# A change to a kernel

A Trainium2 kernel in Tile for eight cores. Each change is traced through the code before it is run; then its result is given, and at the end why.

## The inputs

From the reference program:

~~~python
kernel_name = 'mk_decoder_preln_d1_seqx_r8_2ab441'
~~~

The reference program's inputs, by name, type and shape, before any split over the cores:

~~~text
x: bfloat16 [4, 256, 128]
ctx_1024: bfloat16 [4, 256, 128]
L0_attn_W_qkv: bfloat16 [3072, 128]
L0_attn_b_qkv: bfloat16 [3072]
L0_attn_W_o: bfloat16 [128, 1024]
L0_attn_b_o: bfloat16 [128]
L0_xattn_Wq: bfloat16 [128, 128]
L0_xattn_bq: bfloat16 [128]
L0_xattn_Wk: bfloat16 [128, 128]
L0_xattn_bk: bfloat16 [128]
L0_xattn_Wv: bfloat16 [128, 128]
L0_xattn_bv: bfloat16 [128]
L0_xattn_Wo: bfloat16 [128, 128]
L0_xattn_bo: bfloat16 [128]
L0_ffn_Wr: bfloat16 [128, 8]
L0_ffn_br: bfloat16 [8]
L0_ffn_W1: bfloat16 [8, 128, 512]
L0_ffn_b1: bfloat16 [8, 512]
L0_ffn_W2: bfloat16 [8, 512, 128]
L0_ffn_b2: bfloat16 [8, 128]
~~~

## The kernel

This version passes the check below.

~~~python
import concourse.tile as tile, concourse.bass as bass
from concourse import mybir
from concourse.replica_groups import get_cc_xor_peer_info
BF = mybir.dt.bfloat16
F32 = mybir.dt.float32
A = mybir.ActivationFunctionType
AX = mybir.AxisListType
ALU = mybir.AluOpType
EPS_RMS = 1.1920929e-07
EPS_LN = 1e-05
ET = mybir.EngineType
def input_shard_spec():
    return {
        "x": (("core_a", "core_b"), None, None),
        "ctx_1024": (("core_a", "core_b"), None, None),
        "L0_attn_W_qkv": ("hbm", None),
        "L0_attn_b_qkv": ("hbm",),
        "L0_attn_W_o": (None, "hbm"),
    }
def kernel(tc, ins, outs):
    nc = tc.nc
    out = outs[0]
    G = [list(range(8))]
    PE, DVE, ACT, POOL, SP = nc.tensor, nc.vector, nc.scalar, nc.gpsimd, nc.sync
    with tc.sbuf_pool(name="sb", bufs=1) as sb, tc.psum_pool(name="pp", bufs=7) as pp, tc.psum_pool(name="pw", bufs=1) as pw, \
            tc.manual_schedule(engines={ET.PE, ET.DVE, ET.Activation, ET.Pool, ET.SP}):
        def S(name, shape, dt=BF):
            return sb.tile(shape, dt, name=name)
        def bank():
            return pp.tile([128, 512], F32, name="bank")
        def bankb():
            return pp.tile([128, 1024], BF, name="bankb", tag="bank")
        def row(ap):
            return ap.rearrange("(o n) -> o n", o=1)
        def col(ap):
            return ap.rearrange("(p o) -> p o", o=1)
        xt = S("xt", [128, 2, 128])
        wqkv = S("wqkv", [128, 4, 3, 128])
        bq4 = S("bq4", [4, 128, 3])
        bqr = S("bqr", [1, 1536])
        ctx = S("ctx", [128, 2, 128])
        wo = S("wo", [128, 4, 128])
        xw = {n: S("x" + n, [128, 128]) for n in ("Wk", "Wv", "Wq", "Wo")}
        xbc = {n: S("x" + n, [128, 1]) for n in ("bq", "bk", "bv")}
        xbo = S("xbo", [1, 128])
        xo = S("xo", [128, 128])
        bo = S("bo", [128, 128])
        wr = S("wr", [128, 8])
        br = S("br", [1, 8])
        b1c = S("b1c", [128, 128])
        b2r = S("b2r", [1, 8, 128])
        w1 = S("w1", [128, 8, 512])
        w2 = S("w2", [128, 8, 4, 128])
        SP.dma_start(out=xt[:], in_=ins["x"][0].rearrange("(b p) d -> p b d", p=128))
        SP.dma_start(out=wqkv[:], in_=ins["L0_attn_W_qkv"].rearrange("(g p c) d -> p g c d", p=128, c=3))
        ACT.dma_start(out=bq4[:], in_=ins["L0_attn_b_qkv"].rearrange("(g p c) -> g p c", p=128, c=3))
        ACT.preload_act_table_set("natural_log_exp_and_others")
        SP.dma_start(out=ctx[:], in_=ins["ctx_1024"][0].rearrange("(b p) d -> p b d", p=128))
        SP.dma_start(out=xw["Wk"][:], in_=ins["L0_xattn_Wk"][:, :])
        SP.dma_start(out=bqr[:], in_=row(ins["L0_attn_b_qkv"]))
        SP.dma_start(out=xbc["bk"][:], in_=col(ins["L0_xattn_bk"]))
        SP.dma_start(out=wo[:], in_=ins["L0_attn_W_o"].rearrange("o (g p) -> o g p", p=128))
        SP.dma_start(out=xw["Wv"][:], in_=ins["L0_xattn_Wv"][:, :])
        SP.dma_start(out=b1c[:, 0:32].rearrange("p (e c) -> p e c", c=4), in_=ins["L0_ffn_b1"].rearrange("e (p c) -> p e c", c=4))
        pid = SP.partition_id()
        SP.dma_start(out=xo[:], in_=ins["x"][0, bass.ds(pid % 2 * 128, 128), :])
        SP.dma_start(out=bo[:], in_=ins["L0_attn_b_o"][:].partition_broadcast(128))
        SP.dma_start(out=xbc["bv"][:], in_=col(ins["L0_xattn_bv"]))
        SP.dma_start(out=xbo[:], in_=row(ins["L0_xattn_bo"]))
        SP.dma_start(out=xw["Wo"][:], in_=ins["L0_xattn_Wo"][:, :])
        SP.dma_start(out=xw["Wq"][:], in_=ins["L0_xattn_Wq"][:, :])
        SP.dma_start(out=xbc["bq"][:], in_=col(ins["L0_xattn_bq"]))
        SP.dma_start(out=b2r[:], in_=ins["L0_ffn_b2"].rearrange("(o e) h -> o e h", o=1))
        SP.dma_start(out=wr[:], in_=ins["L0_ffn_Wr"][:, :])
        SP.dma_start(out=br[:], in_=row(ins["L0_ffn_br"]))
        zb = S("zb", [128, 512])
        DVE.memset(zb[:], 0.0)
        scratch = pw.tile([128, 512], F32, name="scratch")
        def warm(n, cols=512):
            for _ in range(n):
                PE.matmul(scratch[:, 0:cols], lhsT=zb[:, 0:128], rhs=zb[:, 0:cols], start=True, stop=True)
        mk0 = S("mk0", [128, 2, 256])
        DVE.memset(mk0[:], 0.0)
        epsr = S("epsr", [128, 2], F32)
        POOL.memset(epsr[:, 0:1], EPS_RMS * EPS_LN)
        POOL.memset(epsr[:, 1:2], EPS_LN)
        idf = S("idf", [128, 128], F32)
        POOL.memset(idf[:], 0.0)
        POOL.affine_select(out=idf[:], in_=idf[:], compare_op=ALU.not_equal, fill=1.0, base=0, pattern=[[-1, 128]], channel_multiplier=1)
        idb = S("idb", [128, 128])
        POOL.affine_select(out=mk0[:, :, 0:128], in_=mk0[:, :, 0:128], compare_op=ALU.is_ge, fill=-1.0e30, base=0, pattern=[[0, 2], [1, 128]], channel_multiplier=-1)
        ones = S("ones", [1, 128])
        DVE.memset(ones[:], 1.0)
        onesf = S("onesf", [1, 128], F32)
        DVE.memset(onesf[:], 1.0)
        V9 = S("V9", [128, 2, 16, 9])
        DVE.memset(V9[:, :, :, 8:9], 1.0)
        DVE.tensor_copy(idb[:], idf[:])
        pidv = DVE.partition_id()
        POOL.dma_start(out=w1[:], in_=ins["L0_ffn_W1"].rearrange("e d h -> d e h"))
        POOL.dma_start(out=w2[:], in_=ins["L0_ffn_W2"].rearrange("e (p c) d -> p e c d", c=4))
        hm = S("hm", [128, 16], F32)
        POOL.memset(b1c[:, 32:128], 0.0)
        POOL.memset(hm[:], 1.0)
        POOL.affine_select(out=hm[:], in_=hm[:], compare_op=ALU.is_ge, fill=0.0, base=0, pattern=[[-8, 16]], channel_multiplier=1)
        POOL.affine_select(out=hm[:], in_=hm[:], compare_op=ALU.is_ge, fill=0.0, base=7, pattern=[[8, 16]], channel_multiplier=-1)
        hm4 = S("hm4", [128, 4], F32)
        bkf = S("bkf", [128, 1], F32)
        bqxf = S("bqxf", [128, 1], F32)
        POOL.tensor_copy(bkf[:], xbc["bk"][:])
        xb = S("xb", [128, 128], F32)
        POOL.tensor_add(xb[:], xo[:], bo[:])
        Wof = S("Wof", [128, 128], F32)
        wrf = S("wrf", [128, 8], F32)
        brf = S("brf", [1, 8], F32)
        POOL.tensor_copy(Wof[:], xw["Wo"][:])
        POOL.tensor_copy(bqxf[:], xbc["bq"][:])
        POOL.tensor_copy(wrf[:], wr[:])
        POOL.tensor_copy(brf[:], br[:])
        def rstd(mv, name, rms):
            r = S(name, list(mv.shape[:-1]) + [1], F32)
            ACT.activation(r[:], mv[..., 1:2], A.Ln, bias=epsr[:, 0:1] if rms else epsr[:, 1:2], scale=(1.0 + EPS_RMS) if rms else 1.0)
            ACT.activation(r[:], r[:], A.Exp, scale=-0.5)
            return r
        warm(2)
        st = S("st", [128, 2, 6], F32)
        mv = S("mv", [128, 2, 2], F32)
        for b in range(2):
            DVE.bn_stats(st[:, b, :], xt[:, b, :])
        for b in range(2):
            DVE.bn_aggr(mv[:, b, :], st[:, b, :])
        rs = rstd(mv, "rs", True)
        nt = S("nt", [128, 2, 128])
        for b in range(2):
            DVE.tensor_scalar(nt[:, b, :], xt[:, b, :], mv[:, b, 0:1], rs[:, b, :], op0=ALU.subtract, op1=ALU.mult)
        UH = [(0, 2), (1, 3), (4, 6), (5, 7), (0, 2, 4, 6), (1, 3, 5, 7)]
        UN = [256, 256, 256, 256, 128, 128]
        St = [None] * 6
        def smask(u):
            St[u] = bank()
            rhs = mk0[:].rearrange("p a b -> p (a b)") if u < 4 else mk0[:, 0:1, 0:128].to_broadcast([128, 4, 128])
            PE.matmul(St[u][:], lhsT=idb[:], rhs=rhs, start=True, stop=False)
        WT = [S(f"WT{c}", [128, 4, 128]) for c in range(3)]
        def wtrans(c):
            p = bankb()
            for g in range(4):
                PE.transpose(p[:, g * 128 : (g + 1) * 128], wqkv[:, g, c, :], idb[:])
            return p
        def flat(t):
            return t[:].rearrange("p a b -> p (a b)")
        qkp = {}
        qkT = {(c, i): S(f"qkT{c}{i}", [128, 2, 256]) for c in range(2) for i in range(2)}
        def qkfill(c, i):
            qkp[c, i] = bank()
            PE.matmul(qkp[c, i][:], lhsT=bq4[:, :, c], rhs=idb[0:4, 2 * i : 2 * i + 2].unsqueeze(2).to_broadcast([4, 2, 256]), start=True, stop=False)
        def proj(c, i):
            for a in range(2):
                PE.matmul(qkp[c, i][:, a * 256 : (a + 1) * 256], lhsT=WT[c][:, 2 * i + a, :], rhs=nT[:], start=False, stop=(a == 1))
        def qkevac(eng, c, i):
            if eng is ACT:
                ACT.copy(flat(qkT[c, i]), qkp[c, i][:])
            else:
                DVE.tensor_copy(flat(qkT[c, i]), qkp[c, i][:])
        def smm(ua, ub):
            for i in range(len(UH[ua])):
                for u in (ua, ub):
                    h, n = UH[u][i], UN[u]
                    g, r = h // 2, slice(64 * (h % 2), 64 * (h % 2) + 64)
                    kb = 0 if u < 4 else 1
                    PE.matmul(St[u][:, i * n : (i + 1) * n], lhsT=qkT[1, g // 2][r, g % 2, kb * 128 : (kb + 1) * 128], rhs=qkT[0, g // 2][r, g % 2, kb * 128 : 256],
                              start=False, stop=(i == len(UH[u]) - 1))
        Eu = [S(f"E{u}", [128, len(UH[u]), UN[u]]) for u in range(6)]
        den = [S(f"den{u}", [128, len(UH[u])], F32) for u in range(6)]
        vs = [S(f"vs{u}", [128, len(UH[u]), 64]) for u in range(6)]
        junk = S("junk", [128, 256])
        def sexp(u, acc):
            n = UN[u]
            if acc:
                for i in range(len(UH[u])):
                    ACT.activation(Eu[u][:, i, :], St[u][:, i * n : (i + 1) * n], A.Exp, accum_out=den[u][:, i : i + 1])
            else:
                ACT.activation(flat(Eu[u]), St[u][:], A.Exp)
        def ssum(u):
            for i in range(len(UH[u])):
                DVE.tensor_scalar(junk[:, 0 : UN[u]], Eu[u][:, i, :], 1.0, None, op0=ALU.mult, op1=ALU.add, accum_out=den[u][:, i : i + 1])
        pv = [None, None]
        def vscale(u):
            n = len(UH[u])
            h0 = UH[u][0]
            src = pv[0 if u < 4 else 1][:].rearrange("p (h d) -> p h d", d=64)[:, h0 : h0 + 2 * n - 1 : 2, :]
            rec = S(f"rec{u}", [128, n], F32)
            DVE.reciprocal(rec[:], den[u][:])
            DVE.tensor_tensor(vs[u][:], src, rec[:].unsqueeze(2).to_broadcast([128, n, 64]), op=ALU.mult)
        smask(0)
        smask(1)
        warm(2)
        qkfill(0, 0)
        pw0 = wtrans(0)
        ACT.copy(flat(WT[0]), pw0[:, 0:512])
        pw1 = wtrans(1)
        DVE.tensor_copy(flat(WT[1]), pw1[:, 0:512])
        pT = bankb()
        for b in range(2):
            PE.transpose(pT[:, b * 128 : (b + 1) * 128], nt[:, b, :], idb[:])
        qkfill(1, 0)
        nT = S("nT", [128, 256])
        ACT.copy(nT[:], pT[:, 0:256])
        pc = bankb()
        for b in range(2):
            PE.transpose(pc[:, b * 128 : (b + 1) * 128], ctx[:, b, :], idb[:])
        cT = S("cT", [128, 256])
        DVE.tensor_copy(cT[:], pc[:, 0:256])
        proj(0, 0)
        proj(1, 0)
        qkevac(ACT, 0, 0)
        qkevac(DVE, 1, 0)
        qkfill(0, 1)
        proj(0, 1)
        qkfill(1, 1)
        proj(1, 1)
        warm(1)
        smm(0, 1)
        sexp(0, True)
        sexp(1, True)
        qkevac(DVE, 0, 1)
        qkevac(DVE, 1, 1)
        pw2 = wtrans(2)
        DVE.tensor_copy(flat(WT[2]), pw2[:, 0:512])
        smask(2)
        smask(3)
        smm(2, 3)
        sexp(2, False)
        sexp(3, True)
        for kb in range(2):
            pv[kb] = bank()
            PE.matmul(pv[kb][:], lhsT=ones[:], rhs=bqr[:].rearrange("o (n c) -> o c n", c=3)[:, 2, :], start=True, stop=False)
            PE.matmul(pv[kb][:], lhsT=nT[:, kb * 128 : (kb + 1) * 128], rhs=flat(WT[2]), start=False, stop=True)
        smask(4)
        smask(5)
        smm(4, 5)
        sexp(4, True)
        sexp(5, True)
        vscale(0)
        vscale(1)
        pk = bank()
        PE.matmul(pk[:, 0:256], lhsT=xw["Wk"][:], rhs=cT[:], start=True, stop=True)
        kc = S("kc", [128, 256])
        DVE.tensor_scalar(kc[:], pk[:, 0:256], bkf[:], None, op0=ALU.add)
        ssum(2)
        vscale(2)
        vscale(3)
        pwo = bankb()
        for g in range(4):
            PE.transpose(pwo[:, g * 128 : (g + 1) * 128], wo[:, g, :], idb[:])
        WoT = S("WoT", [128, 4, 128])
        DVE.tensor_copy(flat(WoT), pwo[:, 0:512])
        DVE.reduce_sum(hm4[:], hm[:].rearrange("p (a j) -> p j a", j=4), axis=AX.X)
        KX = S("KX", [128, 4, 256])
        for j in range(4):
            DVE.tensor_scalar(KX[:, j, :], kc[:], hm4[:, j : j + 1], None, op0=ALU.mult)
        pz = [bank(), bank()]
        for u in range(2):
            PE.matmul(pz[u][:], lhsT=zb[0:1, 0:128], rhs=zb[0:1, :], start=True, stop=False)
        def zmm(h, kb):
            g = h // 2
            u = [i for i in range(6) if h in UH[i] and (i < 4) == (kb == 0)][0]
            i = UH[u].index(h)
            o = pz[g // 2][64 * (h % 2) : 64 * (h % 2) + 64, (g % 2) * 256 : (g % 2) * 256 + 256]
            if kb == 0:
                PE.matmul(o, lhsT=vs[u][:, i, :], rhs=Eu[u][:, i, :], start=False, stop=False)
            else:
                PE.matmul(o[:, 128:256], lhsT=vs[u][:, i, :], rhs=Eu[u][:, i, :], start=False, stop=(g % 2 == 1))
        for h in range(8):
            zmm(h, 0)
        pvv = bank()
        for b in range(2):
            PE.matmul(pvv[:, b * 128 : (b + 1) * 128], lhsT=cT[:, b * 128 : (b + 1) * 128], rhs=xw["Wv"][:], start=True, stop=True)
        pb1 = bankb()
        PE.transpose(pb1[:, 0:128], b1c[:], idb[:])
        b1T = S("b1T", [128, 128])
        warm(3)
        vscale(4)
        vscale(5)
        for h in range(8):
            zmm(h, 1)
        zT = [S(f"zT{g}", [128, 256]) for g in range(4)]
        for g in range(4):
            (DVE.tensor_copy if g % 2 == 0 else ACT.copy)(zT[g][:], pz[g // 2][:, (g % 2) * 256 : (g % 2) * 256 + 256])
        warm(2)
        po = [bank(), bank()]
        for g in range(4):
            for qb in range(2):
                PE.matmul(po[qb][:, 0:128], lhsT=zT[g][:, qb * 128 : (qb + 1) * 128], rhs=WoT[:, g, :], start=(g == 0), stop=(g == 3))
        part = S("part", [128, 2, 128], F32)
        DVE.tensor_copy(part[:, 0, :], po[0][:, 0:128])
        ACT.copy(part[:, 1, :], po[1][:, 0:128])
        recv = S("recv", [128, 128], F32)
        with tc.collective(replica_groups=G, shared_outs=[recv[:]], sems=1, stream="pair") as cc:
            (sem,) = cc.sems
            for arm in tc.SwitchCoreId([ET.Pool], n=128):
                pi = get_cc_xor_peer_info(arm.logical, 1, node_id_4=arm.node_id_4)
                cc.remote_dma(recv[:], part[:, 1 - arm.logical % 2, :], remote_sem=sem, pid=pi.peer_pid, routing_id=pi.peer_routing_id, dma_engine_mask=pi.peer_dma_mask)
                cnt = bin(pi.peer_dma_mask).count("1")
            cc.wait_inc(sem, cnt, acquire=[recv[:]])
        ACT.copy(b1T[:], pb1[:, 0:128])
        ACT.copy(V9[:, :, :, 0:8], pvv[:, 0:256].rearrange("p (b h d) -> p b h d", b=2, d=8))
        pcv = bank()
        PE.matmul(pcv[:, 0:128], lhsT=xbc["bv"][:].to_broadcast([128, 128]), rhs=xw["Wo"][:], start=True, stop=False)
        PE.matmul(pcv[:, 0:128], lhsT=ones[:], rhs=xbo[:], start=False, stop=True)
        warm(6)
        x2a = S("x2a", [128, 128], F32)
        DVE.tensor_add(x2a[:], part[:, bass.ds(pidv % 2, 1), :].rearrange("p a b -> p (a b)"), xb[:])
        x2 = S("x2", [128, 128], F32)
        DVE.tensor_add(x2[:], x2a[:], recv[:])
        def layernorm(xin, name, dt, fill=None):
            s6 = S(name + "s", [128, 6], F32)
            DVE.bn_stats(s6[:], xin[:])
            m2 = S(name + "m", [128, 2], F32)
            DVE.bn_aggr(m2[:], s6[:])
            r = rstd(m2, name + "r", False)
            if fill:
                fill()
            y = S(name, [128, 128], dt)
            DVE.tensor_scalar(y[:], xin[:], m2[:, 0:1], r[:], op0=ALU.subtract, op1=ALU.mult)
            return y
        x2c = S("x2c", [128, 128], F32)
        n2 = layernorm(x2, "n2", BF, lambda: DVE.tensor_add(x2c[:], pcv[:, 0:128], x2[:]))
        pt2 = bankb()
        PE.transpose(pt2[:, 0:128], n2[:], idb[:])
        n2T = S("n2T", [128, 128])
        DVE.tensor_copy(n2T[:], pt2[:, 0:128])
        warm(1)
        pq2 = bank()
        PE.matmul(pq2[:, 0:128], lhsT=xw["Wq"][:], rhs=n2T[:], start=True, stop=True)
        QT = S("QT", [128, 128])
        DVE.tensor_scalar(QT[:], pq2[:, 0:128], bqxf[:], None, op0=ALU.add)
        warm(1)
        E2 = {}
        pO = [None, None]
        On = S("On", [128, 2, 64], F32)
        r16 = S("r16", [128, 2, 8, 1], F32)
        OT = [S(f"OT{i}", [128, 128], F32) for i in range(2)]
        def s2(hf, kb):
            ps = [bank(), bank()]
            for j in range(4):
                for qd in range(2):
                    quad = hf * 2 + qd
                    r = slice(32 * quad, 32 * quad + 32)
                    PE.matmul(ps[qd][:, j * 128 : (j + 1) * 128], lhsT=KX[r, j, kb * 128 : (kb + 1) * 128], rhs=QT[r, :], start=True, stop=True, tile_position=(32 * quad, 0))
            for qd in range(2):
                e = E2[hf * 2 + qd, kb] = S(f"E2_{hf}{qd}{kb}", [128, 4, 128])
                ACT.activation(flat(e), ps[qd][:], A.Exp, scale=float(8.0**-0.5))
        def pv2(hf):
            pO[hf] = bank()
            for hh in range(8):
                for kb in range(2):
                    h = hf * 8 + hh
                    PE.matmul(pO[hf][:, hh * 9 : hh * 9 + 9], lhsT=E2[h // 4, kb][:, h % 4, :], rhs=V9[:, kb, h, :], start=(kb == 0), stop=(kb == 1))
            pOv = pO[hf][:, 0:72].rearrange("p (h d) -> p h d", d=9)
            DVE.reciprocal(r16[:, hf, :, :], pOv[:, :, 8:9])
            DVE.tensor_tensor(On[:, hf, :].rearrange("p (h d) -> p h d", d=8), pOv[:, :, 0:8], r16[:, hf, :, :].to_broadcast([128, 8, 8]), op=ALU.mult)
        def ot2(hf):
            pot = bank()
            r = slice(64 * hf, 64 * hf + 64)
            PE.transpose(pot[r, 0:128], On[:, hf, :], idf[:])
            DVE.tensor_copy(OT[hf][r, :], pot[r, 0:128])
        ph = [None] * 8
        def b1fill(e):
            ph[e] = bank()
            PE.matmul(ph[e][:], lhsT=b1T[:], rhs=idb[:, 4 * e : 4 * e + 4].unsqueeze(2).to_broadcast([128, 4, 128]), start=True, stop=False)
        s2(0, 0)
        s2(0, 1)
        warm(2)
        s2(1, 0)
        warm(1)
        pv2(0)
        s2(1, 1)
        ot2(0)
        px = bank()
        PE.matmul(px[:, 0:128], lhsT=OT[0][0:64, :], rhs=Wof[0:64, :], start=True, stop=False)
        warm(3)
        pv2(1)
        b1fill(0)
        b1fill(1)
        ot2(1)
        b1fill(2)
        PE.matmul(px[:, 0:128], lhsT=OT[1][64:128, :], rhs=Wof[64:128, :], start=False, stop=True)
        x3 = S("x3", [128, 128], F32)
        DVE.tensor_add(x3[:], px[:, 0:128], x2c[:])
        b1fill(3)
        warm(6)
        n3 = layernorm(x3, "n3", F32)
        pt3 = bank()
        PE.transpose(pt3[:, 0:128], n3[:], idf[:])
        n3T = S("n3T", [128, 128])
        ACT.copy(n3T[:], pt3[:, 0:128])
        n3Tf = S("n3Tf", [128, 128], F32)
        DVE.tensor_copy(n3Tf[:], pt3[:, 0:128])
        H = [S(f"H{e}", [128, 512]) for e in range(8)]
        def up(e):
            fill = ph[e] is not None
            if not fill:
                ph[e] = bank()
            for c in range(4):
                PE.matmul(ph[e][:, c * 128 : (c + 1) * 128], lhsT=w1[:, e, c::4], rhs=n3T[:], start=not fill, stop=(not fill or c == 3))
        def relu_act(e):
            ACT.activation(H[e][:], ph[e][:], A.Relu)
        def relu_dve(e):
            DVE.tensor_scalar(H[e][:], ph[e][:], 0.0, None, op0=ALU.max)
        accs = [x3]
        wn = S("wn", [128, 8], F32)
        yo = {}
        def down(e):
            yo[e] = bank()
            PE.matmul(yo[e][:, 0:128], lhsT=ones[:], rhs=b2r[:, e, :], start=True, stop=False)
            for c in range(4):
                PE.matmul(yo[e][:, 0:128], lhsT=H[e][:, c * 128 : (c + 1) * 128], rhs=w2[:, e, c, :], start=False, stop=(c == 3))
        def acc(e):
            nacc = S(f"acc{e}", [128, 128], F32 if len(accs) < 8 else BF)
            DVE.scalar_tensor_tensor(nacc[:], yo[e][:, 0:128], wn[:, e : e + 1], accs[-1][:], op0=ALU.mult, op1=ALU.add)
            accs.append(nacc)
        up(0)
        relu_act(0)
        psc = bank()
        PE.matmul(psc[:, 0:8], lhsT=onesf[:], rhs=brf[:], start=True, stop=False)
        PE.matmul(psc[:, 0:8], lhsT=n3Tf[:], rhs=wrf[:], start=False, stop=True)
        up(1)
        sc = S("sc", [128, 8], F32)
        DVE.tensor_copy(sc[:], psc[:, 0:8])
        top = S("top", [128, 8], F32)
        DVE.max(top[:], sc[:])
        ml = S("ml", [128, 1], F32)
        DVE.tensor_scalar(ml[:], top[:, 0:1], -1.0, None, op0=ALU.mult)
        relu_dve(1)
        ex = S("ex", [128, 8], F32)
        ACT.activation(ex[:], sc[:], A.Exp, bias=ml[:])
        up(2)
        relu_act(2)
        wgt = S("wgt", [128, 8], F32)
        ssm = S("ssm", [128, 1], F32)
        DVE.scalar_tensor_tensor(wgt[:], sc[:], top[:, 1:2], ex[:], op0=ALU.is_ge, op1=ALU.mult, accum_out=ssm[:])
        rsm = S("rsm", [128, 1], F32)
        DVE.reciprocal(rsm[:], ssm[:])
        DVE.tensor_scalar(wn[:], wgt[:], rsm[:], None, op0=ALU.mult)
        up(3)
        relu_act(3)
        down(0)
        acc(0)
        b1fill(4)
        up(4)
        relu_dve(4)
        down(1)
        b1fill(5)
        up(5)
        relu_act(5)
        acc(1)
        down(2)
        b1fill(6)
        up(6)
        relu_act(6)
        acc(2)
        down(3)
        b1fill(7)
        up(7)
        relu_act(7)
        acc(3)
        for e in range(4, 8):
            down(e)
            acc(e)
        every = S("every", [128, 8, 128])
        with tc.collective(replica_groups=G, shared_outs=[every[:]], sems=1) as cc:
            (sem,) = cc.sems
            inc = cc.remote_dma_broadcast_einops(every[:], accs[-1][:], remote_sem=sem, repeat="R p f -> S p R f")
            cc.wait_inc(sem, inc, acquire=[every[:]])
        SP.dma_start(out=out.rearrange("a (b p) d -> p (a b) d", p=128), in_=every[:])
~~~

## The check

Each version is built for the chip and then run in the instruction-level simulator with its race detector on. The run must end, and the outputs must be finite and agree with the reference within bounds. A version can fail by a data race, a semaphore race, a deadlock, NaN or inf, wrong values, a read of memory that it has not written, or a refusal by the build. The simulator fills memory that was never written with NaN and refuses most reads of bytes that still belong to an earlier tile. Tile gives a tile its slot at its first write; tiles of one tag take their slots in the order in which the code first writes them, while other ready work may be reordered; a deadlock over slots is found when the kernel is built.

## Change 1, to the kernel above

~~~diff
--- before.py
+++ after.py
@@ -9,6 +9,8 @@
 EPS_RMS = 1.1920929e-07
 EPS_LN = 1e-05
 ET = mybir.EngineType
+I32 = mybir.dt.int32
+DEN_LO, DEN_HI = 1.0e25, 1.0e25
 def input_shard_spec():
     return {
         "x": (("core_a", "core_b"), None, None),
@@ -36,8 +38,7 @@
             return ap.rearrange("(p o) -> p o", o=1)
         xt = S("xt", [128, 2, 128])
         wqkv = S("wqkv", [128, 4, 3, 128])
-        bq4 = S("bq4", [4, 128, 3])
-        bqr = S("bqr", [1, 1536])
+        bq4 = S("bq4", [128, 128, 3])
         ctx = S("ctx", [128, 2, 128])
         wo = S("wo", [128, 4, 128])
         xw = {n: S("x" + n, [128, 128]) for n in ("Wk", "Wv", "Wq", "Wo")}
@@ -48,33 +49,35 @@
         wr = S("wr", [128, 8])
         br = S("br", [1, 8])
         b1c = S("b1c", [128, 128])
-        b2r = S("b2r", [1, 8, 128])
+        b2 = S("b2", [128, 128])
         w1 = S("w1", [128, 8, 512])
         w2 = S("w2", [128, 8, 4, 128])
+        zb = S("zb", [128, 512])
+        DVE.memset(zb[:], 0.0)
+        DVE.memset(bq4[:], 0.0)
+        POOL.memset(b2[:], 0.0)
+        POOL.memset(b1c[:, 32:128], 0.0)
         SP.dma_start(out=xt[:], in_=ins["x"][0].rearrange("(b p) d -> p b d", p=128))
         SP.dma_start(out=wqkv[:], in_=ins["L0_attn_W_qkv"].rearrange("(g p c) d -> p g c d", p=128, c=3))
-        ACT.dma_start(out=bq4[:], in_=ins["L0_attn_b_qkv"].rearrange("(g p c) -> g p c", p=128, c=3))
+        ACT.dma_start(out=bq4[0:4], in_=ins["L0_attn_b_qkv"].rearrange("(g p c) -> g p c", p=128, c=3))
         ACT.preload_act_table_set("natural_log_exp_and_others")
+        ACT.dma_start(out=xbc["bk"][:], in_=col(ins["L0_xattn_bk"]))
         SP.dma_start(out=ctx[:], in_=ins["ctx_1024"][0].rearrange("(b p) d -> p b d", p=128))
         SP.dma_start(out=xw["Wk"][:], in_=ins["L0_xattn_Wk"][:, :])
-        SP.dma_start(out=bqr[:], in_=row(ins["L0_attn_b_qkv"]))
-        SP.dma_start(out=xbc["bk"][:], in_=col(ins["L0_xattn_bk"]))
         SP.dma_start(out=wo[:], in_=ins["L0_attn_W_o"].rearrange("o (g p) -> o g p", p=128))
         SP.dma_start(out=xw["Wv"][:], in_=ins["L0_xattn_Wv"][:, :])
         SP.dma_start(out=b1c[:, 0:32].rearrange("p (e c) -> p e c", c=4), in_=ins["L0_ffn_b1"].rearrange("e (p c) -> p e c", c=4))
         pid = SP.partition_id()
-        SP.dma_start(out=xo[:], in_=ins["x"][0, bass.ds(pid % 2 * 128, 128), :])
+        SP.dma_start(out=xo[:], in_=ins["x"][0].rearrange("(p t) d -> p t d", t=2)[:, bass.ds(pid % 2, 1), :].rearrange("p t d -> p (t d)"))
         SP.dma_start(out=bo[:], in_=ins["L0_attn_b_o"][:].partition_broadcast(128))
         SP.dma_start(out=xbc["bv"][:], in_=col(ins["L0_xattn_bv"]))
         SP.dma_start(out=xbo[:], in_=row(ins["L0_xattn_bo"]))
         SP.dma_start(out=xw["Wo"][:], in_=ins["L0_xattn_Wo"][:, :])
         SP.dma_start(out=xw["Wq"][:], in_=ins["L0_xattn_Wq"][:, :])
         SP.dma_start(out=xbc["bq"][:], in_=col(ins["L0_xattn_bq"]))
-        SP.dma_start(out=b2r[:], in_=ins["L0_ffn_b2"].rearrange("(o e) h -> o e h", o=1))
+        SP.dma_start(out=b2[0:8, :], in_=ins["L0_ffn_b2"][:, :])
         SP.dma_start(out=wr[:], in_=ins["L0_ffn_Wr"][:, :])
         SP.dma_start(out=br[:], in_=row(ins["L0_ffn_br"]))
-        zb = S("zb", [128, 512])
-        DVE.memset(zb[:], 0.0)
         scratch = pw.tile([128, 512], F32, name="scratch")
         def warm(n, cols=512):
             for _ in range(n):
@@ -89,6 +92,8 @@
         POOL.affine_select(out=idf[:], in_=idf[:], compare_op=ALU.not_equal, fill=1.0, base=0, pattern=[[-1, 128]], channel_multiplier=1)
         idb = S("idb", [128, 128])
         POOL.affine_select(out=mk0[:, :, 0:128], in_=mk0[:, :, 0:128], compare_op=ALU.is_ge, fill=-1.0e30, base=0, pattern=[[0, 2], [1, 128]], channel_multiplier=-1)
+        onec = S("onec", [128, 1], F32)
+        DVE.memset(onec[:], 1.0)
         ones = S("ones", [1, 128])
         DVE.memset(ones[:], 1.0)
         onesf = S("onesf", [1, 128], F32)
@@ -97,10 +102,7 @@
         DVE.memset(V9[:, :, :, 8:9], 1.0)
         DVE.tensor_copy(idb[:], idf[:])
         pidv = DVE.partition_id()
-        POOL.dma_start(out=w1[:], in_=ins["L0_ffn_W1"].rearrange("e d h -> d e h"))
-        POOL.dma_start(out=w2[:], in_=ins["L0_ffn_W2"].rearrange("e (p c) d -> p e c d", c=4))
         hm = S("hm", [128, 16], F32)
-        POOL.memset(b1c[:, 32:128], 0.0)
         POOL.memset(hm[:], 1.0)
         POOL.affine_select(out=hm[:], in_=hm[:], compare_op=ALU.is_ge, fill=0.0, base=0, pattern=[[-8, 16]], channel_multiplier=1)
         POOL.affine_select(out=hm[:], in_=hm[:], compare_op=ALU.is_ge, fill=0.0, base=7, pattern=[[8, 16]], channel_multiplier=-1)
@@ -108,15 +110,29 @@
         bkf = S("bkf", [128, 1], F32)
         bqxf = S("bqxf", [128, 1], F32)
         POOL.tensor_copy(bkf[:], xbc["bk"][:])
+        POOL.dma_start(out=w1[:], in_=ins["L0_ffn_W1"].rearrange("e d h -> d e h"))
+        POOL.dma_start(out=w2[:], in_=ins["L0_ffn_W2"].rearrange("e (p c) d -> p e c d", c=4))
         xb = S("xb", [128, 128], F32)
         POOL.tensor_add(xb[:], xo[:], bo[:])
-        Wof = S("Wof", [128, 128], F32)
-        wrf = S("wrf", [128, 8], F32)
-        brf = S("brf", [1, 8], F32)
-        POOL.tensor_copy(Wof[:], xw["Wo"][:])
-        POOL.tensor_copy(bqxf[:], xbc["bq"][:])
-        POOL.tensor_copy(wrf[:], wr[:])
-        POOL.tensor_copy(brf[:], br[:])
+        def check_rows(d, name):
+            n = d.shape[-1]
+            c1 = S(name + "c", [128, n], F32)
+            c2 = S(name + "d", [128, n], F32)
+            cnt = S(name + "n", [128, 1], F32)
+            DVE.tensor_scalar(c1[:], d, DEN_LO, None, op0=ALU.is_ge)
+            DVE.scalar_tensor_tensor(c2[:], d, DEN_HI, c1[:], op0=ALU.is_le, op1=ALU.mult, accum_out=cnt[:])
+            return cnt
+        def check_sum(cnt):
+            p = bank()
+            PE.matmul(p[0:1, 0:1], lhsT=cnt[:], rhs=onec[:], start=True, stop=True)
+            return p
+        def check_flag(p, n, name):
+            fl = S(name, [1, 1], I32)
+            DVE.tensor_scalar(fl[:], p[0:1, 0:1], 128.0 * n - 0.5, None, op0=ALU.is_lt)
+            return fl
+        def load_flag(fl):
+            return nc.values_load(fl[0:1, 0:1], engines=(ET.Pool, ET.Activation, ET.PE, ET.DVE), min_val=0, max_val=1,
+                                  skip_runtime_bounds_check_because="the flag is the result of a comparison")
         def rstd(mv, name, rms):
             r = S(name, list(mv.shape[:-1]) + [1], F32)
             ACT.activation(r[:], mv[..., 1:2], A.Ln, bias=epsr[:, 0:1] if rms else epsr[:, 1:2], scale=(1.0 + EPS_RMS) if rms else 1.0)
@@ -152,7 +168,7 @@
         qkT = {(c, i): S(f"qkT{c}{i}", [128, 2, 256]) for c in range(2) for i in range(2)}
         def qkfill(c, i):
             qkp[c, i] = bank()
-            PE.matmul(qkp[c, i][:], lhsT=bq4[:, :, c], rhs=idb[0:4, 2 * i : 2 * i + 2].unsqueeze(2).to_broadcast([4, 2, 256]), start=True, stop=False)
+            PE.matmul(qkp[c, i][:], lhsT=bq4[:, :, c], rhs=idb[:, 2 * i : 2 * i + 2].unsqueeze(2).to_broadcast([128, 2, 256]), start=True, stop=False)
         def proj(c, i):
             for a in range(2):
                 PE.matmul(qkp[c, i][:, a * 256 : (a + 1) * 256], lhsT=WT[c][:, 2 * i + a, :], rhs=nT[:], start=False, stop=(a == 1))
@@ -161,137 +177,182 @@
                 ACT.copy(flat(qkT[c, i]), qkp[c, i][:])
             else:
                 DVE.tensor_copy(flat(qkT[c, i]), qkp[c, i][:])
-        def smm(ua, ub):
-            for i in range(len(UH[ua])):
-                for u in (ua, ub):
+        def smm(*us):
+            for i in range(len(UH[us[0]])):
+                for u in us:
                     h, n = UH[u][i], UN[u]
                     g, r = h // 2, slice(64 * (h % 2), 64 * (h % 2) + 64)
                     kb = 0 if u < 4 else 1
                     PE.matmul(St[u][:, i * n : (i + 1) * n], lhsT=qkT[1, g // 2][r, g % 2, kb * 128 : (kb + 1) * 128], rhs=qkT[0, g // 2][r, g % 2, kb * 128 : 256],
                               start=False, stop=(i == len(UH[u]) - 1))
         Eu = [S(f"E{u}", [128, len(UH[u]), UN[u]]) for u in range(6)]
-        den = [S(f"den{u}", [128, len(UH[u])], F32) for u in range(6)]
+        dens = S("dens", [128, 16], F32)
+        UO = [0, 2, 4, 6, 8, 12]
+        den = [dens[:, UO[u] : UO[u] + len(UH[u])] for u in range(6)]
         vs = [S(f"vs{u}", [128, len(UH[u]), 64]) for u in range(6)]
-        junk = S("junk", [128, 256])
         def sexp(u, acc):
             n = UN[u]
             if acc:
                 for i in range(len(UH[u])):
-                    ACT.activation(Eu[u][:, i, :], St[u][:, i * n : (i + 1) * n], A.Exp, accum_out=den[u][:, i : i + 1])
+                    ACT.activation(Eu[u][:, i, :], St[u][:, i * n : (i + 1) * n], A.Exp, accum_out=dens[:, UO[u] + i : UO[u] + i + 1])
             else:
                 ACT.activation(flat(Eu[u]), St[u][:], A.Exp)
-        def ssum(u):
-            for i in range(len(UH[u])):
-                DVE.tensor_scalar(junk[:, 0 : UN[u]], Eu[u][:, i, :], 1.0, None, op0=ALU.mult, op1=ALU.add, accum_out=den[u][:, i : i + 1])
         pv = [None, None]
+        rec = S("rec", [128, 16], F32)
+        def vrec(a, b):
+            DVE.reciprocal(rec[:, a:b], dens[:, a:b])
         def vscale(u):
             n = len(UH[u])
             h0 = UH[u][0]
             src = pv[0 if u < 4 else 1][:].rearrange("p (h d) -> p h d", d=64)[:, h0 : h0 + 2 * n - 1 : 2, :]
-            rec = S(f"rec{u}", [128, n], F32)
-            DVE.reciprocal(rec[:], den[u][:])
-            DVE.tensor_tensor(vs[u][:], src, rec[:].unsqueeze(2).to_broadcast([128, n, 64]), op=ALU.mult)
+            DVE.tensor_tensor(vs[u][:], src, rec[:, UO[u] : UO[u] + n].unsqueeze(2).to_broadcast([128, n, 64]), op=ALU.mult)
         smask(0)
         smask(1)
         warm(2)
-        qkfill(0, 0)
+        pw1 = wtrans(1)
+        DVE.tensor_copy(flat(WT[1]), pw1[:, 0:512])
         pw0 = wtrans(0)
         ACT.copy(flat(WT[0]), pw0[:, 0:512])
-        pw1 = wtrans(1)
-        DVE.tensor_copy(flat(WT[1]), pw1[:, 0:512])
         pT = bankb()
         for b in range(2):
             PE.transpose(pT[:, b * 128 : (b + 1) * 128], nt[:, b, :], idb[:])
         qkfill(1, 0)
+        qkfill(0, 0)
         nT = S("nT", [128, 256])
-        ACT.copy(nT[:], pT[:, 0:256])
+        DVE.tensor_copy(nT[:], pT[:, 0:256])
+        proj(1, 0)
+        proj(0, 0)
+        qkevac(ACT, 0, 0)
         pc = bankb()
         for b in range(2):
             PE.transpose(pc[:, b * 128 : (b + 1) * 128], ctx[:, b, :], idb[:])
         cT = S("cT", [128, 256])
         DVE.tensor_copy(cT[:], pc[:, 0:256])
-        proj(0, 0)
-        proj(1, 0)
-        qkevac(ACT, 0, 0)
         qkevac(DVE, 1, 0)
+        DVE.reduce_sum(hm4[:], hm[:].rearrange("p (a j) -> p j a", j=4), axis=AX.X)
         qkfill(0, 1)
         proj(0, 1)
         qkfill(1, 1)
         proj(1, 1)
-        warm(1)
         smm(0, 1)
         sexp(0, True)
         sexp(1, True)
+        pk = bank()
+        PE.matmul(pk[:, 0:256], lhsT=xw["Wk"][:], rhs=cT[:], start=True, stop=True)
         qkevac(DVE, 0, 1)
         qkevac(DVE, 1, 1)
         pw2 = wtrans(2)
         DVE.tensor_copy(flat(WT[2]), pw2[:, 0:512])
         smask(2)
         smask(3)
+        def pvmm(kb):
+            pv[kb] = bank()
+            for g in range(4):
+                PE.matmul(pv[kb][:, g * 128 : (g + 1) * 128], lhsT=idb[:, g : g + 1].to_broadcast([128, 128]), rhs=bq4[:, :, 2], start=(g == 0), stop=False)
+            PE.matmul(pv[kb][:], lhsT=nT[:, kb * 128 : (kb + 1) * 128], rhs=flat(WT[2]), start=False, stop=True)
         smm(2, 3)
         sexp(2, False)
         sexp(3, True)
-        for kb in range(2):
-            pv[kb] = bank()
-            PE.matmul(pv[kb][:], lhsT=ones[:], rhs=bqr[:].rearrange("o (n c) -> o c n", c=3)[:, 2, :], start=True, stop=False)
-            PE.matmul(pv[kb][:], lhsT=nT[:, kb * 128 : (kb + 1) * 128], rhs=flat(WT[2]), start=False, stop=True)
         smask(4)
         smask(5)
         smm(4, 5)
         sexp(4, True)
         sexp(5, True)
+        pvmm(0)
+        kc = S("kc", [128, 256])
+        DVE.tensor_scalar(kc[:], pk[:, 0:256], bkf[:], None, op0=ALU.add)
+        KX = S("KX", [128, 4, 256])
+        for j in range(4):
+            POOL.tensor_scalar(KX[:, j, :], kc[:], hm4[:, j : j + 1], None, op0=ALU.mult)
+        Wof = S("Wof", [128, 128], F32)
+        wrf = S("wrf", [128, 8], F32)
+        brf = S("brf", [1, 8], F32)
+        POOL.tensor_copy(Wof[:], xw["Wo"][:])
+        POOL.tensor_copy(bqxf[:], xbc["bq"][:])
+        POOL.tensor_copy(wrf[:], wr[:])
+        POOL.tensor_copy(brf[:], br[:])
+        b1f = S("b1f", [128, 32], F32)
+        POOL.tensor_copy(b1f[:], b1c[:, 0:32])
+        DVE.reduce_sum(dens[:, 4:6], Eu[2][:], axis=AX.X)
+        vrec(0, 8)
         vscale(0)
         vscale(1)
-        pk = bank()
-        PE.matmul(pk[:, 0:256], lhsT=xw["Wk"][:], rhs=cT[:], start=True, stop=True)
-        kc = S("kc", [128, 256])
-        DVE.tensor_scalar(kc[:], pk[:, 0:256], bkf[:], None, op0=ALU.add)
-        ssum(2)
         vscale(2)
         vscale(3)
+        pvmm(1)
         pwo = bankb()
         for g in range(4):
             PE.transpose(pwo[:, g * 128 : (g + 1) * 128], wo[:, g, :], idb[:])
         WoT = S("WoT", [128, 4, 128])
+        vrec(8, 12)
+        vscale(4)
         DVE.tensor_copy(flat(WoT), pwo[:, 0:512])
-        DVE.reduce_sum(hm4[:], hm[:].rearrange("p (a j) -> p j a", j=4), axis=AX.X)
-        KX = S("KX", [128, 4, 256])
-        for j in range(4):
-            DVE.tensor_scalar(KX[:, j, :], kc[:], hm4[:, j : j + 1], None, op0=ALU.mult)
-        pz = [bank(), bank()]
-        for u in range(2):
-            PE.matmul(pz[u][:], lhsT=zb[0:1, 0:128], rhs=zb[0:1, :], start=True, stop=False)
+        pz = [None] * 4
+        def zfill(g):
+            pz[g] = bank()
+            PE.matmul(pz[g][:, 0:256], lhsT=zb[:, 0:128], rhs=zb[:, 0:256], start=True, stop=False)
         def zmm(h, kb):
             g = h // 2
             u = [i for i in range(6) if h in UH[i] and (i < 4) == (kb == 0)][0]
             i = UH[u].index(h)
-            o = pz[g // 2][64 * (h % 2) : 64 * (h % 2) + 64, (g % 2) * 256 : (g % 2) * 256 + 256]
+            o = pz[g][64 * (h % 2) : 64 * (h % 2) + 64, 0:256]
             if kb == 0:
                 PE.matmul(o, lhsT=vs[u][:, i, :], rhs=Eu[u][:, i, :], start=False, stop=False)
             else:
-                PE.matmul(o[:, 128:256], lhsT=vs[u][:, i, :], rhs=Eu[u][:, i, :], start=False, stop=(g % 2 == 1))
-        for h in range(8):
+                PE.matmul(o[:, 128:256], lhsT=vs[u][:, i, :], rhs=Eu[u][:, i, :], start=False, stop=True)
+        for g in range(4):
+            zfill(g)
+        for h in range(4):
             zmm(h, 0)
-        pvv = bank()
-        for b in range(2):
-            PE.matmul(pvv[:, b * 128 : (b + 1) * 128], lhsT=cT[:, b * 128 : (b + 1) * 128], rhs=xw["Wv"][:], start=True, stop=True)
-        pb1 = bankb()
-        PE.transpose(pb1[:, 0:128], b1c[:], idb[:])
-        b1T = S("b1T", [128, 128])
-        warm(3)
-        vscale(4)
+        warm(1)
+        for h in range(4, 8):
+            zmm(h, 0)
+        warm(2)
+        for h in (0, 2, 4, 6):
+            zmm(h, 1)
+        vrec(12, 16)
         vscale(5)
-        for h in range(8):
+        cnt1 = check_rows(dens[:], "k1")
+        pf1 = check_sum(cnt1)
+        for h in (1, 3, 5, 7):
             zmm(h, 1)
         zT = [S(f"zT{g}", [128, 256]) for g in range(4)]
-        for g in range(4):
-            (DVE.tensor_copy if g % 2 == 0 else ACT.copy)(zT[g][:], pz[g // 2][:, (g % 2) * 256 : (g % 2) * 256 + 256])
-        warm(2)
-        po = [bank(), bank()]
-        for g in range(4):
+        part = S("part", [128, 2, 128], F32)
+        def zevac():
+            for g in range(4):
+                (DVE.tensor_copy if g % 2 == 0 else ACT.copy)(zT[g][:], pz[g][:, 0:256])
+        po = [None, None]
+        def oproj():
             for qb in range(2):
-                PE.matmul(po[qb][:, 0:128], lhsT=zT[g][:, qb * 128 : (qb + 1) * 128], rhs=WoT[:, g, :], start=(g == 0), stop=(g == 3))
-        part = S("part", [128, 2, 128], F32)
+                if po[qb] is None:
+                    po[qb] = bank()
+            for g in range(4):
+                for qb in range(2):
+                    PE.matmul(po[qb][:, 0:128], lhsT=zT[g][:, qb::2], rhs=WoT[:, g, :], start=(g == 0), stop=(g == 3))
+        fl1 = check_flag(pf1, 16, "fl1")
+        zevac()
+        rv1 = load_flag(fl1)
+        oproj()
+        with tc.If(rv1 > 0):
+            nm1 = S("nm1", [128, 16], F32)
+            for kb in range(2):
+                pvmm(kb)
+                for u in range(4) if kb == 0 else (4, 5):
+                    n, k = UN[u], len(UH[u])
+                    smask(u)
+                    smm(u)
+                    DVE.tensor_reduce(nm1[:, UO[u] : UO[u] + k], St[u][:].rearrange("p (h q) -> p h q", q=n), axis=AX.X, op=ALU.max, negate=True)
+                    for i in range(k):
+                        ACT.activation(Eu[u][:, i, :], St[u][:, i * n : (i + 1) * n], A.Exp, bias=nm1[:, UO[u] + i : UO[u] + i + 1], accum_out=dens[:, UO[u] + i : UO[u] + i + 1])
+                    vrec(UO[u], UO[u] + k)
+                    vscale(u)
+            for g in range(4):
+                zfill(g)
+            for kb in range(2):
+                for h in range(8):
+                    zmm(h, kb)
+            zevac()
+            oproj()
         DVE.tensor_copy(part[:, 0, :], po[0][:, 0:128])
         ACT.copy(part[:, 1, :], po[1][:, 0:128])
         recv = S("recv", [128, 128], F32)
@@ -302,6 +363,12 @@
                 cc.remote_dma(recv[:], part[:, 1 - arm.logical % 2, :], remote_sem=sem, pid=pi.peer_pid, routing_id=pi.peer_routing_id, dma_engine_mask=pi.peer_dma_mask)
                 cnt = bin(pi.peer_dma_mask).count("1")
             cc.wait_inc(sem, cnt, acquire=[recv[:]])
+        pvv = bank()
+        for b in range(2):
+            PE.matmul(pvv[:, b * 128 : (b + 1) * 128], lhsT=cT[:, b * 128 : (b + 1) * 128], rhs=xw["Wv"][:], start=True, stop=True)
+        pb1 = bankb()
+        PE.transpose(pb1[:, 0:128], b1c[:], idb[:])
+        b1T = S("b1T", [128, 128])
         ACT.copy(b1T[:], pb1[:, 0:128])
         ACT.copy(V9[:, :, :, 0:8], pvv[:, 0:256].rearrange("p (b h d) -> p b h d", b=2, d=8))
         pcv = bank()
@@ -312,7 +379,7 @@
         DVE.tensor_add(x2a[:], part[:, bass.ds(pidv % 2, 1), :].rearrange("p a b -> p (a b)"), xb[:])
         x2 = S("x2", [128, 128], F32)
         DVE.tensor_add(x2[:], x2a[:], recv[:])
-        def layernorm(xin, name, dt, fill=None):
+        def layernorm(xin, name, dt, fill=None, y=None):
             s6 = S(name + "s", [128, 6], F32)
             DVE.bn_stats(s6[:], xin[:])
             m2 = S(name + "m", [128, 2], F32)
@@ -320,7 +387,7 @@
             r = rstd(m2, name + "r", False)
             if fill:
                 fill()
-            y = S(name, [128, 128], dt)
+            y = y or S(name, [128, 128], dt)
             DVE.tensor_scalar(y[:], xin[:], m2[:, 0:1], r[:], op0=ALU.subtract, op1=ALU.mult)
             return y
         x2c = S("x2c", [128, 128], F32)
@@ -335,7 +402,7 @@
         QT = S("QT", [128, 128])
         DVE.tensor_scalar(QT[:], pq2[:, 0:128], bqxf[:], None, op0=ALU.add)
         warm(1)
-        E2 = {}
+        E2 = {(q, kb): S(f"E2_{q}{kb}", [128, 4, 128]) for q in range(4) for kb in range(2)}
         pO = [None, None]
         On = S("On", [128, 2, 64], F32)
         r16 = S("r16", [128, 2, 8, 1], F32)
@@ -348,8 +415,7 @@
                     r = slice(32 * quad, 32 * quad + 32)
                     PE.matmul(ps[qd][:, j * 128 : (j + 1) * 128], lhsT=KX[r, j, kb * 128 : (kb + 1) * 128], rhs=QT[r, :], start=True, stop=True, tile_position=(32 * quad, 0))
             for qd in range(2):
-                e = E2[hf * 2 + qd, kb] = S(f"E2_{hf}{qd}{kb}", [128, 4, 128])
-                ACT.activation(flat(e), ps[qd][:], A.Exp, scale=float(8.0**-0.5))
+                ACT.activation(flat(E2[hf * 2 + qd, kb]), ps[qd][:], A.Exp, scale=float(8.0**-0.5))
         def pv2(hf):
             pO[hf] = bank()
             for hh in range(8):
@@ -372,24 +438,56 @@
         s2(0, 1)
         warm(2)
         s2(1, 0)
-        warm(1)
+        warm(2)
         pv2(0)
         s2(1, 1)
+        warm(2)
         ot2(0)
-        px = bank()
-        PE.matmul(px[:, 0:128], lhsT=OT[0][0:64, :], rhs=Wof[0:64, :], start=True, stop=False)
-        warm(3)
+        b1fill(0)
         pv2(1)
-        b1fill(0)
+        px = [bank()]
+        PE.matmul(px[0][:, 0:128], lhsT=OT[0][0:64, :], rhs=Wof[0:64, :], start=True, stop=False)
         b1fill(1)
+        cnt2 = check_rows(r16[:].rearrange("p a h o -> p (a h o)"), "k2")
         ot2(1)
         b1fill(2)
-        PE.matmul(px[:, 0:128], lhsT=OT[1][64:128, :], rhs=Wof[64:128, :], start=False, stop=True)
+        PE.matmul(px[0][:, 0:128], lhsT=OT[1][64:128, :], rhs=Wof[64:128, :], start=False, stop=True)
+        pf2 = check_sum(cnt2)
         x3 = S("x3", [128, 128], F32)
-        DVE.tensor_add(x3[:], px[:, 0:128], x2c[:])
-        b1fill(3)
-        warm(6)
-        n3 = layernorm(x3, "n3", F32)
+        n3 = S("n3", [128, 128], F32)
+        def ln3(k, fill=None):
+            DVE.tensor_add(x3[:], px[0][:, 0:128], x2c[:])
+            layernorm(x3, "n3" + k, F32, fill, n3)
+        def xo2():
+            b1fill(3)
+            warm(5)
+        fl2 = check_flag(pf2, 16, "fl2")
+        rv2 = []
+        ln3("a", lambda: rv2.append(load_flag(fl2)))
+        xo2()
+        with tc.If(rv2[0] > 0):
+            scale = float(8.0**-0.5)
+            nm2 = S("nm2", [128, 16], F32)
+            Eq = S("Eq", [128, 256])
+            for h in range(16):
+                r = slice(32 * (h // 4), 32 * (h // 4) + 32)
+                ps = bank()
+                PE.matmul(ps[:, 0:256], lhsT=QT[r, :], rhs=KX[r, h % 4, :], start=True, stop=True, tile_position=(32 * (h // 4), 0))
+                DVE.tensor_reduce(nm2[:, h : h + 1], ps[:, 0:256], axis=AX.X, op=ALU.max, negate=True)
+                DVE.tensor_scalar(nm2[:, h : h + 1], nm2[:, h : h + 1], scale, None, op0=ALU.mult)
+                ACT.activation(Eq[:], ps[:, 0:256], A.Exp, bias=nm2[:, h : h + 1], scale=scale)
+                pe = bankb()
+                for kb in range(2):
+                    PE.transpose(pe[:, kb * 128 : (kb + 1) * 128], Eq[:, kb * 128 : (kb + 1) * 128], idb[:])
+                for kb in range(2):
+                    DVE.tensor_copy(E2[h // 4, kb][:, h % 4, :], pe[:, kb * 128 : (kb + 1) * 128])
+            for hf in range(2):
+                pv2(hf)
+                ot2(hf)
+                if hf == 0:
+                    px[0] = bank()
+                PE.matmul(px[0][:, 0:128], lhsT=OT[hf][64 * hf : 64 * hf + 64, :], rhs=Wof[64 * hf : 64 * hf + 64, :], start=(hf == 0), stop=(hf == 1))
+            ln3("b")
         pt3 = bank()
         PE.transpose(pt3[:, 0:128], n3[:], idf[:])
         n3T = S("n3T", [128, 128])
@@ -407,16 +505,22 @@
             ACT.activation(H[e][:], ph[e][:], A.Relu)
         def relu_dve(e):
             DVE.tensor_scalar(H[e][:], ph[e][:], 0.0, None, op0=ALU.max)
+        def relu_dve4(e):
+            for c in range(4):
+                DVE.tensor_scalar(H[e][:, c * 128 : (c + 1) * 128], ph[e][:, c * 128 : (c + 1) * 128], b1f[:, 4 * e + c : 4 * e + c + 1], 0.0, op0=ALU.add, op1=ALU.max)
+        def relu_act4(e):
+            for c in range(4):
+                ACT.activation(H[e][:, c * 128 : (c + 1) * 128], ph[e][:, c * 128 : (c + 1) * 128], A.Relu, bias=b1f[:, 4 * e + c : 4 * e + c + 1])
         accs = [x3]
         wn = S("wn", [128, 8], F32)
+        fin = S("fin", [128, 128])
         yo = {}
         def down(e):
             yo[e] = bank()
-            PE.matmul(yo[e][:, 0:128], lhsT=ones[:], rhs=b2r[:, e, :], start=True, stop=False)
             for c in range(4):
-                PE.matmul(yo[e][:, 0:128], lhsT=H[e][:, c * 128 : (c + 1) * 128], rhs=w2[:, e, c, :], start=False, stop=(c == 3))
+                PE.matmul(yo[e][:, 0:128], lhsT=H[e][:, c * 128 : (c + 1) * 128], rhs=w2[:, e, c, :], start=(c == 0), stop=(c == 3))
         def acc(e):
-            nacc = S(f"acc{e}", [128, 128], F32 if len(accs) < 8 else BF)
+            nacc = S(f"acc{e}", [128, 128], F32) if e < 7 else fin
             DVE.scalar_tensor_tensor(nacc[:], yo[e][:, 0:128], wn[:, e : e + 1], accs[-1][:], op0=ALU.mult, op1=ALU.add)
             accs.append(nacc)
         up(0)
@@ -446,23 +550,29 @@
         relu_act(3)
         down(0)
         acc(0)
-        b1fill(4)
         up(4)
-        relu_dve(4)
+        relu_dve4(4)
         down(1)
-        b1fill(5)
+        pwt = bank()
+        PE.transpose(pwt[0:8, 0:128], wn[:], idf[:])
+        wnT = S("wnT", [8, 128])
+        ACT.copy(wnT[:], pwt[0:8, 0:128])
         up(5)
-        relu_act(5)
+        relu_act4(5)
         acc(1)
         down(2)
-        b1fill(6)
         up(6)
-        relu_act(6)
+        relu_act4(6)
+        pb2 = bank()
+        PE.matmul(pb2[:, 0:128], lhsT=wnT[:], rhs=b2[0:8, :], start=True, stop=True)
         acc(2)
         down(3)
         b1fill(7)
         up(7)
         relu_act(7)
+        accb = S("accb", [128, 128], F32)
+        DVE.tensor_add(accb[:], pb2[:, 0:128], accs[-1][:])
+        accs.append(accb)
         acc(3)
         for e in range(4, 8):
             down(e)
@@ -470,6 +580,6 @@
         every = S("every", [128, 8, 128])
         with tc.collective(replica_groups=G, shared_outs=[every[:]], sems=1) as cc:
             (sem,) = cc.sems
-            inc = cc.remote_dma_broadcast_einops(every[:], accs[-1][:], remote_sem=sem, repeat="R p f -> S p R f")
+            inc = cc.remote_dma_broadcast_einops(every[:], fin[:], remote_sem=sem, repeat="R p f -> S p R f")
             cc.wait_inc(sem, inc, acquire=[every[:]])
-        SP.dma_start(out=out.rearrange("a (b p) d -> p (a b) d", p=128), in_=every[:])
+        SP.dma_start(out=out.rearrange("a (p t) d -> p a (t d)", t=2), in_=every[:].rearrange("p (a t) d -> p a (t d)", t=2))
~~~

### Trace

1. Hunks in order.
   - Constants: `DEN_LO, DEN_HI = 1.0e25, 1.0e25`.
   - `bq4` grows to [128,128,3], zeroed and then loaded in rows 0:4. `bqr` goes. `b2` [128,128] replaces `b2r`.
   - `xo` loads rows of one parity. `zb` moves up, `onec` is new, and the weight DMAs move.
   - Helpers `check_rows`, `check_sum`, `check_flag` and `load_flag` appear.
   - `qkfill` uses K=128. `smm` is variadic. `dens` [128,16] and `rec` merge six tiles each.
   - Attention is reordered, `pz` becomes four banks, and `KX` moves to Pool.
   - The first `tc.If` recomputes attention. `pvv` and `pb1` move after the exchange.
   - `E2` is made up front. `px` becomes a list. The second `tc.If` recomputes cross-attention.
   - The feed-forward puts biases for e=4..6 into the relu, and b2 goes through `wnT`. `fin` and a new output layout end the kernel.

2. What do the bounds do? `c1 = d >= 1e25` and `c2 = (d <= 1e25) * c1`, so ordinary denominators count 0. `check_flag` compares 0 with 128*16-0.5 = 2047.5 by `is_lt`, giving 1. Both `If` blocks are therefore expected to run every time, and the output rests on the recomputed paths. Those paths compute real results, so this is a forced fallback, not a stub.

3. Bias in `qkfill`: out[m,(a,n)] = sum_k bq4[k,m,c]*idb[k,2i+a] = bq4[2i+a,m,c]. Rows 4..127 are zero by `DVE.memset(bq4[:], 0.0)`, written before the ACT DMA to the overlapping rows, which Tile orders. In `pvmm`, g=0 starts and clears the bank's bits. For g=1..3, `start=False` meets clear bits on disjoint columns and overwrites, as the Trainium skill's PSUM page says. The nT product then adds over all 512 columns.

4. Slots before the first `If` (seven of tag bank): St0, St1, pw1, pw0, pT, qkp10, qkp00 fill all seven. `pc` is the eighth, and pw1's DVE copy is written earlier, so it frees. Next come qkp01 and qkp11, then pk, pw2, St2, St3, St4, St5 and pv0, each after exits already written. Later pv1 and pz0..3 are 5, pf1 is 6. po0 and po1 follow `vscale(5)`, `check_flag` and `zevac`. No wait points forward.

5. Slots inside the first `If`: po0 and po1 are live, plus pv[kb] and one or two St, so about 5. Then four pz with po are 6. `po[qb] is None` is false, so `oproj` rewrites the same banks, and the part copies after the `If` read them.

6. Are the recomputed numbers right? St[u] has keys on partitions and queries on the free axis, and both the old `accum_out` and the new `tensor_reduce` work along that axis. With bias -max per unit head, exp(s-max)/sum equals the old ratio. Unit 4 (n=128, k=4): nm1 columns 8..11, dens 8..11, vrec(8,12), vscale with src heads 0,2,4,6. Masked scores of -1e30 give 0. `tensor_reduce` takes one PSUM input and writes fp32 in SBUF, which is legal.

7. Could `smask(u)` then `smm(u)` collide as row tiles in one bank? The mask matmul uses all 128 rows, and each unit's heads have one parity, hence one row group (0:64 or 64:128). The forbidden case in the PSUM page is different row tiles of one tiling mode. The full-array matmul shares rows with its successor, and matmuls complete in program order by the TensorE page.

8. `zfill(g)` writes columns 0:256 on all quadrants with start. `zmm(h,0)` then adds to 0:256 and `zmm(h,1)` to 128:256. Partition halves of one quadrant are never split, since 64 spans two quadrants.

9. Parity layout: part[:,qb,:] uses `zT[g][:, qb::2]`, tokens 2p+qb. `xo` takes row 2p+pid%2. The peer receives `1 - arm.logical % 2`. The output writes slot 2a+t to row 2p+t of batch a. All four agree.

10. Second `If`, head 5: r = 32:64, j=1, ps[q,key] with 256 keys. nm2 = -max, times scale, matches `scale=scale`. Eq is transposed per kb to [key,q] and lands in `E2[1,kb][:,1,:]`, the layout `pv2` reads. Heads 0 and 15 map to E2[0] slot 0 and E2[3] slot 3. Eq has one buffer; head 6's exp must follow head 5's transposes, a tile WAR that Tile guards.

11. Slots there: ph0..ph3 are 4. The old px ended at `ln3("a")`, pf2 at `fl2`. Heads add ps and pe, 6 in all. Then pO, pot and px make 7. For hf=1 pO and pot take freed slots, since the reciprocal, multiply and copy of hf=0 are already written. Exactly seven, with no eighth.

12. px takes rows 0:64, then rows 64:128, in one bank: a row-tile conflict? The second matmul needs OT[1], copied by DVE from a PE transpose issued after the first matmul. Matmuls complete in order, so the first has ended.

13. `layernorm` has `y = y or S(...)` with n3 passed, and a tile handle is ordinarily truthy. Names "n3a…" and "n3b…" differ. x3 and n3 are overwritten whole in the `If`, and pt3 reads afterwards.

14. Flags: fl is int32, holds 1, and is loaded by Pool, ACT, PE and DVE. The blocks use PE, DVE and ACT only, so every user has the register; SP runs nothing inside.

15. Feed-forward: for e=4, `ph[4]` is None, so every chunk starts. Bits clear but data of other columns stay. b1f[:,4e+c] holds b1[e,4p+c], matching `w1[:, e, c::4]`. wn [128,8] transposes to [8,128]; wnT.T @ b2[0:8] adds the biases once, through accb before acc(3). b2's memset precedes its DMA. acc(7) writes fin, which is broadcast.

16. Pool's new work: `KX` reads kc and hm4 in SBUF, both written earlier by DVE; no PSUM operand. V9 columns 0:8 and b1T are written before pv2 and b1fill. All 16 dens columns are written before `check_rows`.

17. The riskiest access is the forced second block with all seven banks in use. It closes because `DVE.tensor_add(x3[:], px[0][:, 0:128], x2c[:])` in `ln3("a")` ends the old px before the block. What remains is how the builder treats conditional blocks and the flag load, which the printed lines do not show failing. The forecast is a pass.

Verdict before the run: it passes the check (chance of passing: 77 in 100).

### Result

The version deadlocked.

~~~text
concourse.bass_interp.DeadlockException: Deadlock detected!
Tile bank_873 (needed by I-870, BassTileConditionalBlock from kernel.py::468) is waiting for a slot of tag 'bank' (without tag= or offset=, a tile's tag is its name) of pool 'pp' (bufs=7); only 4 of that tag's slots are held (by bank_806, bank_829, bank_839, bank_863), but this control-flow block can't start until as many are free as its body uses.
If the tiles on a line above must be live at the same time, raise bufs= for their tag or give some of them another tag.
Core 0, ins I-1090, InstMatmult from kernel.py::492 deadlocked waiting for instruction I-1088, InstTensorScalarPtr from kernel.py::391 to complete in instruction I-1090
Core 0, ins I-1090, InstMatmult from kernel.py::492 deadlocked waiting for instruction I-870, BassTileConditionalBlock from kernel.py::468 to start in instruction I-1090
Core 0, ins I-1090, InstMatmult from kernel.py::492 deadlocked waiting for instruction I-1077, InstMatmult from kernel.py::431 to start in instruction I-1090
Core 0, ins I-1092, InstTensorCopy from kernel.py::494 deadlocked waiting for instruction I-1090, InstMatmult from kernel.py::492 to complete in instruction I-1092
Core 0, ins I-1092, InstTensorCopy from kernel.py::494 deadlocked waiting for instruction I-870, BassTileConditionalBlock from kernel.py::468 to start in instruction I-1092
Core 0, ins I-1092, InstTensorCopy from kernel.py::494 deadlocked waiting for instruction I-1077, InstMatmult from kernel.py::431 to start in instruction I-1092
Core 0, ins I-1094, InstTensorCopy from kernel.py::496 deadlocked waiting for instruction I-1092, InstTensorCopy from kernel.py::494 to complete in instruction I-1094
Core 0, ins I-1094, InstTensorCopy from kernel.py::496 deadlocked waiting for instruction I-870, BassTileConditionalBlock from kernel.py::468 to start in instruction I-1094
[cut]
~~~

## Trying a fix

The first line of the message names the conditional block at kernel.py::468, `with tc.If(rv2[0] > 0):`. It needs slots of tag `bank`; four of seven are held. Counted in code order, `b1fill(0)` to `b1fill(3)` precede the block and their tiles `ph[0]` to `ph[3]` end only in the relus of `up(0)` to `up(3)` behind it. These are likely the four listed banks. Three slots are free, and the block starts only when the whole count of its body is free, so that count exceeds three. The later instructions then wait for the block. The change set this off by adding the block behind the fills. One repair is to let no fill be live across it. The fills read only `b1T` and `idb`, so they can follow the block. In the first block only `po[0]` and `po[1]` stay live, and both are used inside. The message is cut.

~~~diff
--- before.py
+++ after.py
@@ -444,12 +444,9 @@
         warm(2)
         ot2(0)
-        b1fill(0)
         pv2(1)
         px = [bank()]
         PE.matmul(px[0][:, 0:128], lhsT=OT[0][0:64, :], rhs=Wof[0:64, :], start=True, stop=False)
-        b1fill(1)
         cnt2 = check_rows(r16[:].rearrange("p a h o -> p (a h o)"), "k2")
         ot2(1)
-        b1fill(2)
         PE.matmul(px[0][:, 0:128], lhsT=OT[1][64:128, :], rhs=Wof[64:128, :], start=False, stop=True)
         pf2 = check_sum(cnt2)
@@ -460,5 +457,4 @@
             layernorm(x3, "n3" + k, F32, fill, n3)
         def xo2():
-            b1fill(3)
             warm(5)
         fl2 = check_flag(pf2, 16, "fl2")
@@ -489,4 +485,6 @@
                 PE.matmul(px[0][:, 0:128], lhsT=OT[hf][64 * hf : 64 * hf + 64, :], rhs=Wof[64 * hf : 64 * hf + 64, :], start=(hf == 0), stop=(hf == 1))
             ln3("b")
+        for e in range(4):
+            b1fill(e)
         pt3 = bank()
         PE.transpose(pt3[:, 0:128], n3[:], idf[:])
~~~

At the second block the old `px` and `pf2` have had their last reads, so all seven slots can come free whatever number up to seven the body takes. Behind the block four fills and `pt3` make five, and the later order is as before. The fills still precede `up(0)` to `up(3)`. What remains is a fault in the always-taken recomputation, in the flag load or in the numbers, which the build error could have hidden. Chance of passing: 80 in 100.

The patched version was refused by the build.

~~~text
(Matmult: I-833)Source Kernel "test_kernel:timed_kernel"File "kernel.py",line 431 [INTERNAL_ERROR] [NCC_IBIR151] PSUM partition on transpose matrix multiplication outputs must be 0, got partition 64 instead! - Please open a support ticket at https:/issues/new. You may also be able to obtain more information using the 'XLA_IR_DEBUG' and 'XLA_HLO_DEBUG' environment variables.
~~~

### A second try, on top of the first

The run shows that the first fault is gone: the slot deadlock is no longer reported, and a refusal that it hid now shows. The message names a transpose at kernel.py::431 whose PSUM output starts at partition 64, where 0 is required. That line is `PE.transpose(pot[r, 0:128], On[:, hf, :], idf[:])` in `ot2`; `r` starts at `64 * hf`, so only `hf` = 1 gives 64. Both `ot2(1)` and the loop in the second block reach it. The passing kernel holds the same line, so the diff does not show why the refusal comes only now. A repair can start the output at 0 and still leave half 1 on partitions 64 to 127, where `OT[1]` and `Wof[64:128, :]` are read. Transposing both halves of `On` for `hf` = 1 does that. Every other printed transpose starts at partition 0.

~~~diff
--- before.py
+++ after.py
@@ -429,5 +429,6 @@
             pot = bank()
             r = slice(64 * hf, 64 * hf + 64)
-            PE.transpose(pot[r, 0:128], On[:, hf, :], idf[:])
+            m = 64 * hf + 64
+            PE.transpose(pot[0:m, 0:128], flat(On)[:, 0:m], idf[:])
             DVE.tensor_copy(OT[hf][r, :], pot[r, 0:128])
         ph = [None] * 8
~~~

For `hf` = 0 nothing changes. For `hf` = 1 all 128 columns are transposed, and column 64+k lands on partition 64+k, which the copy of `pot[r, 0:128]` reads. Half 0 of `On` is written earlier by `pv2(0)` in both places, so nothing unwritten is read. The output is one bank as before, so the slot count stays. A further build rule or a wrong number in the forced blocks may still be hidden. Chance of passing: 77 in 100.

The patched version passed the check.

The patched version passed in the simulator and was not run on a chip. The moved fills cure the deadlock, which the first run no longer reports, and the full transpose cures the refusal. The first patch alone was refused, and the changed transpose was not run without the moved fills. Given up are the fills' places before the block and a narrower second transpose. `DEN_LO, DEN_HI = 1.0e25, 1.0e25` still forces both recomputations and is another place to mend.

## Why change 1 failed

The deciding rule comes from the first message: a block "can't start until as many are free as its body uses". It never started with three slots free and did start once the fills had moved behind it, so its body is charged with four to seven; no figure is printed. The charge is not simply the number of `bank()` calls: the first block makes 12 with `po[0]` and `po[1]` live across it, and the patched version contains it unchanged. Before the change there was no conditional block behind the fills, so the fills could hold four slots while the tiles behind them took turns in the rest.

The second fault has its own rule: the build wanted this transpose's PSUM output to start at partition 0. The unchanged kernel passes with the same line, so the printed text does not show what in the change exposes it.

On a chip. The build stops while the instructions are being ordered, so no program exists and nothing reaches a chip.

The trace in hindsight. Step 11 went wrong. It found the right tight place and the right four held tiles, but concluded "Exactly seven, with no eighth". It estimated that the body has three tiles live at once and took that as what the block needs. It never asked what a block must have free before it starts. The data flow does not explain the charge through `ps` or `pO`: `pe` is written from `Eq`, after the last read of `ps`, and `px[0]` is written from `OT[0]`, after the last reads of `pO[0]` and `pot`. Even three is more than a strict text-order count gives, yet the builder charged at least four. The warning in the code was a body with 32 + 5 = 37 calls for a tile and only three slots left, while `b1fill` had no need to come before the block.

Step 5 used the same kind of count for the first block, which has five slots left; that block built unchanged. Step 17 named the second block as the riskiest place, but closed it with the end of the old `px`, which leaves the body's own charge unexamined. Step 2's reading of the bounds is right but does not bear on either build failure. No step examined the start partition of the output in `ot2`, and with the same line in a passing kernel there was little reason to.

To carry over. When a change puts tile allocations inside a conditional block, subtract the tiles of that tag that stay live across the block from `bufs`, and do not assume that the block is charged only a hand-counted peak of live tiles. Where little is left, move behind the block the tiles that need not be written before it, or take the body's tiles once and reuse them. A line carried over from a passing version can still be refused in the changed one.
